# A change to a kernel

A Trainium2 kernel in raw Bass. Each change is traced through the code before it is run; then its result is given, and at the end why.

## The inputs

From the reference program:

~~~python
kernel_name = 'mk_vit_tower_d1_tok_img1024_r4_1ed54f'
~~~

The reference program's inputs, by name, type and shape:

~~~text
x: float32 [64, 3, 224, 224]
L0_tok_W: float32 [768, 256]
L0_attn_in_w: float32 [256, 256]
L0_attn_in_b: float32 [256]
L0_attn_mod_w1: float32 [256, 1024]
L0_attn_mod_b1: float32 [1024]
L0_attn_mod_w2: float32 [1024, 256]
L0_attn_mod_b2: float32 [256]
L0_attn_kernel: float32 [256, 64]
L0_attn_out_w: float32 [256, 256]
L0_attn_out_b: float32 [256]
L0_ffn_base_W: float32 [256, 256]
L0_ffn_base_b: float32 [256]
L0_ffn_shared_A: float32 [16, 256]
L0_ffn_shared_B: float32 [256, 16]
L0_ffn_routed_A: float32 [6, 16, 256]
L0_ffn_routed_B: float32 [6, 256, 16]
L0_ffn_router_W: float32 [6, 256]
L0_ffn_router_b: float32 [6]
~~~

## The kernel

This version passes the check below. Parts that the changes do not touch are left out, as marked.

~~~python
from collections import namedtuple
from contextlib import ExitStack
import numpy as np
import concourse.bass as bass
from concourse import mybir
F32 = mybir.dt.float32
F32R = mybir.dt.float32r
I32 = mybir.dt.int32
U16 = mybir.dt.uint16
ACT = mybir.ActivationFunctionType
ALU = mybir.AluOpType
AX_X = mybir.AxisListType.X
# ... lines 13 to 18 left out
HID = 1024
# ... lines 20 to 26 left out
PAIR = 2
GROUPS = IMAGES // PAIR
GT = PAIR * N_TOK
KT = FLAT // P
DH = DIM // P
HC = HID // P
HALF = N_TOK // 2
NF = HALF + 1
NFP = NF + 1
BANK = 512
TILE = 128
TILES = 3
N_TILES = IMAGES * N_TOK // TILE
ROUNDS = GROUPS + 1
H_SLOTS = 12
X1_RING = 2 * GT
Y_TILES = 5
Y_RING = Y_TILES * TILE
CHUNKS = ((0, 1), (1, 2), (2, 4), (4, 6))
ALONE = 2
ROW = 3 * TILE + DIM
CONSTS = (DIM, DH, DH, HC, TILES * EXPERTS, TILES * EXPERTS * EXPERTS)
RSQRT_MAGIC, RSQRT_K1, RSQRT_K2 = 1595932665.0, 0.703952253, 2.38924456
TINY = 1.1754944e-38
LOG2_E, ROUND, LEAST_EXP, EXP_BIAS, EXP_UNIT = 1.4426950408889634, 1.5 * 2.0 ** 23, -87.0, 127.0, 2.0 ** 23
EXP2_POLY = (0.0001546734499, 0.001340038947, 0.009618036033,
             0.05550327361, 0.2402265108, 0.6931472066)
LN_STEPS = 16
# ... lines 55 to 66 stand in the diff
    return tuple(range(3 * d, min(3 * d + 3, N_TILES)))
def ring_spans(start, n, ring):
    done = 0
    while done < n:
        at = (start + done) % ring
        length = min(n - done, ring - at)
        yield done, at, length
        done += length
def in_range(g):
    return 0 <= g < GROUPS
def tower_program(nc: bass.Bass, first, x_first, x_second, x_third, x_fourth, x_rest, tok_w, in_w, w1, w2, taps_d, out_w,
                  base_wt, shared_d, route_w, routed_bt, consts_d, quad_consts_d, ident_d, dft_d, inverse_d, out):
    ctx = ExitStack()
    with ctx:
        def sb(name, shape, dt=F32):
            return ctx.enter_context(nc.sbuf_tensor(name, shape, dt))
        def sem(name):
            return ctx.enter_context(nc.semaphore(name))
        def pair(name, shape):
            return sb(name + "_h", shape, F32R), sb(name + "_l", shape, F32R)
        tokw_h, tokw_l = pair("tokw", [P, KT, DIM])
        inw_h, inw_l = pair("inw", [P, DH, DIM])
        w1_h, w1_l = pair("w1", [P, DH, HID])
        w2_h, w2_l = pair("w2", [P, HC, DIM])
        outw_h, outw_l = pair("outw", [P, DH, DIM])
        wide_h, wide_l = pair("wide", [P, DH, WIDE])
        routedb_h, routedb_l = pair("routedb", [ROUTED + 1, DIM])
        dft_h, dft_l = pair("dft", [NF, 2, NFP])
# ... lines 95 to 104 left out
        norm2 = sb("norm2", [P, TILES, DIM])
        x1_h, x1_l = pair("x1", [P, DH, X1_RING])
        x2_h, x2_l = pair("x2", [P, DH, TILES * TILE])
        x_proj = sb("x_proj", [P, DH, GT])
        gelu = sb("gelu", [P, HC, GT])
        gelu_h, gelu_l = pair("gelu", [P, HC, GT])
# ... lines 111 to 124 left out
        gate_cmp = norm2[:, :, :].rearrange("p t d -> p (t d)")[:, 0:2 * TILES * EXPERTS * EXPERTS]\
# ... lines 126 to 128 left out
        turned_halves = prod[:, :, :].bitcast(U16).rearrange("p x n -> p (x n)")
        turned_rows = turned_halves.rearrange("p (n m c) -> p n m c", m=DH, c=P)
        turned_halves = turned_halves.rearrange("p (b x n) -> p b x n", b=2, x=2)
        folded_halves = folded[:, :, :, :, :].bitcast(U16).rearrange("p m x i (t b) -> p m b (x i) t", b=2)
        whole = spec_y
        whole_halves = spec_y[:, :, :].bitcast(U16).rearrange("p x (n b) -> p x b n", b=2)
# ... lines 135 to 162 left out
        def quad_norm(t):
            return norm2[:, t, :] if t < TILES else x_proj[:, 0, 0:DIM]
# ... lines 165 to 170 left out
        rows_ps = ctx.enter_context(nc.psum_tensor("rows_ps", [P, 3, BANK], F32))
        rows_flat = rows_ps[:, :, :].rearrange("p b n -> p (b n)")
        def bank(i, use):
            return rotating[:, (USES * i + use) % 3]
        round_routes = rows_ps[:, :, DIM:WIDE]
        quad_out = ((rows_ps[:, 2], bank(GROUPS, OUT)), (rotating[:, 1], rotating[:, 2]))
        quad_turn = (rows_ps[:, 0:2], turn[:, :, :])
        quad_routes = [ps[:, 0:QUAD * ROUTE_COLS].rearrange("p (t c) -> p t c", t=QUAD)
                       for ps in (rows_ps[:, 2], rotating[:, 1])]
        last_inverted = [ps.rearrange("p (i x t) -> p i x t", i=PAIR, x=2) for ps in (rows_ps[:, 1, :], turn[:, 1, :])]
# ... lines 181 to 183 left out
        quad_base = ((rotating[:, 0], rows_ps[:, 0]), (turn[:, 0], turn[:, 1]))
        quad_turned = ((rotating[0:ROUTED, 2, 0:BANK // 2], rotating[0:ROUTED, 2, BANK // 2:BANK]),
                       (rows_ps[0:ROUTED, 1, 0:BANK // 2], rotating[0:ROUTED, 2, 0:BANK // 2]))
# ... lines 187 to 196 left out
        inverse_in = sem("inverse_in")
        quad_consts = sem("quad_consts")
        patches_in = sem("patches_in")
        result_out = sem("result_out")
        clock_ones = sem("clock_ones")
        table_zero = sem("table_zero")
        pad_zero = sem("pad_zero")
        ones_row = sem("ones_row")
        quad_ones_row = sem("quad_ones_row")
        quad_weights = sem("quad_weights")
        tok_w_hi = sem("tok_w_hi")
        weight_hi = sem("weight_hi")
        tok_w_lo = sem("tok_w_lo")
        weight_lo = sem("weight_lo")
        inw_lo = sem("inw_lo")
        w1_lo = sem("w1_lo")
        w2_hi = sem("w2_hi")
        w2_lo = sem("w2_lo")
        dve_first_norm = sem("dve_first_norm")
        dve_first_lo = sem("dve_first_lo")
        setup_mm = sem("setup_mm")
        spectrum_ready = sem("spectrum_ready")
        base_sum = sem("base_sum")
        pe_embed = sem("pe_embed")
        pe_turn_x1 = sem("pe_turn_x1")
        pe_in = sem("pe_in")
        pe_w1 = sem("pe_w1")
        pe_w2 = sem("pe_w2")
# ... lines 225 to 231 stand in the diff
        pe_out = sem("pe_out")
        pe_turn_x2 = sem("pe_turn_x2")
        pe_route = sem("pe_route")
        pe_turn_gated = sem("pe_turn_gated")
        pe_ffn = sem("pe_ffn")
        act_patches_hi = sem("act_patches_hi")
        act_norm1 = sem("act_norm1")
        act_quad_norm = sem("act_quad_norm")
        act_quad_x2 = sem("act_quad_x2")
        act_quad_exp = sem("act_quad_exp")
        act_quad_gated = sem("act_quad_gated")
        dve_quad_h = sem("dve_quad_h")
        dve_quad_norm = sem("dve_quad_norm")
        dve_quad_gated = sem("dve_quad_gated")
        dve_quad_result = sem("dve_quad_result")
        dve_last_fold = sem("dve_last_fold")
        dve_half_spec = sem("dve_half_spec")
        pool_half_spec = sem("pool_half_spec")
        dve_quad_x2 = sem("dve_quad_x2")
        dve_tile_gated = sem("dve_tile_gated")
        QUAD_GATE = 11
        pe_quad_out = sem("pe_quad_out")
        pe_quad_turn = sem("pe_quad_turn")
        pe_quad_routes = sem("pe_quad_routes")
        pe_quad_turned = sem("pe_quad_turned")
        pe_quad_ffn = sem("pe_quad_ffn")
        act_x1_hi = sem("act_x1_hi")
        act_in = sem("act_in")
        act_gelu = sem("act_gelu")
# ... lines 261 to 270 left out
        dve_norm2 = sem("dve_norm2")
# ... lines 272 to 295 left out
        flat_norm2 = norm2[:, :, :].rearrange("p t d -> p (t d)")
# ... lines 297 to 317 left out
        next_rows = [rows_ps[:, 2, 0:DIM], rows_ps[:, 2, DIM:2 * DIM], rows_flat[:, 0:DIM], rows_flat[:, DIM:2 * DIM]]
        def norm1_of(r, t):
            return norm1[:, t, :] if t < TILES else flat_proj[:, 2 * DIM:3 * DIM] if r == 0 else norm2[:, 0, :]
# ... lines 321 to 338 left out
        ORDER = [n for n in splits if n != "w2"]
        LATER = ORDER[2:]
        block = ctx.enter_context(nc.Block())
        @block.sync
        def _(sp):
# ... lines 344 to 353 left out
            def transpose_fold(g):
                for m in range(DH):
# ... lines 356 to 358 left out
                    sp.dma_start_transpose(turned_rows[:, :, m, :], half_rows[:, m]).then_inc(fold_turned, 16)
# ... lines 360 to 387 left out
            for i in range(1, GROUPS):
# ... lines 389 to 395 left out
                if in_range(i - 3):
# ... lines 397 to 405 left out
        def _(pool):
            def split_lo(n):
# ... lines 408 to 410 left out
                ins.then_inc(weight_lo, 1)
# ... lines 412 to 421 left out
            def gelu_lo(g, j):
                pool.wait_ge(act_gelu_hi, 4 * g + j + 1)
                pool.tensor_tensor(gelu_l[:, 2 * j:2 * j + 2, :], gelu[:, 2 * j:2 * j + 2, :],
                                   gelu_h[:, 2 * j:2 * j + 2, :].bitcast(F32), ALU.subtract)\
                    .then_inc(gelu_lo_early, 1)
# ... lines 427 to 462 left out
            for i in range(1, GROUPS):
                mid, tail = i - 1, i - 3
                if i == 1:
                    for n in LATER:
                        split_lo(n)
                else:
                    if in_range(tail):
                        pool.wait_ge(gate_done, tail + 1)
                    gelu_lo(mid, 0)
                    gelu_lo(mid, 1)
# ... lines 473 to 481 left out
            gelu_lo(last, 0)
            gelu_lo(last, 1)
# ... lines 484 to 489 left out
        def _(act):
            def split_hi(n):
# ... lines 492 to 494 left out
                for src, waiting, hi, lo in splits[n]:
                    ins = act.activation(hi, waiting, ACT.Copy)
                ins.then_inc(weight_hi, 1)
            def split_w2_hi(pieces):
                act.wait_ge(weight_in["w2"], 16 * len(splits["w2"]))
                for n in pieces:
                    src, waiting, hi, lo = splits["w2"][n]
                    act.activation(hi, waiting, ACT.Copy).then_inc(w2_hi, 1)
            def patches_hi(r, ks=range(KT)):
# ... lines 504 to 506 left out
                for k in ks:
                    act.activation(patches_h[:, k, 0:n], patches[:, k, 0:n], ACT.Copy).then_inc(act_patches_hi, 1)
            def first_normalise():
                act.wait_ge(dve_ln, LN_STEPS)
                for t in range(2):
                    act.activation(norm1[:, t, :], first_rows[t], ACT.Identity, bias=ln_tmp[:, 1, 0, t:t + 1],
                                   scale=ln_tmp[:, 0, 0, t:t + 1]).then_inc(act_norm1, 1)
            def normalise(r):
# ... lines 515 to 519 left out
                ins.then_inc(act_norm1, 1)
            def first_x1_hi():
                for m in range(DH):
                    act.wait_ge(pe_turn_x1, m + 1)
                    act.activation(x1_h[:, m, 0:BANK], turn[:, m, :], ACT.Copy).then_inc(act_x1_hi, 1)
            def x1_hi(r):
                tiles = intake_tiles(r)
                act.wait_ge(pe_turn_x1, r + 1)
                for off, at, n in ring_spans(tiles[0] * TILE, len(tiles) * TILE, X1_RING):
                    ins = act.activation(x1_h[:, :, at:at + n], turn[:, :, off:off + n], ACT.Copy)
                ins.then_inc(act_x1_hi, 1)
            def project(g, ms):
                for m in ms:
                    act.wait_ge(pe_in, DH * g + m + 1)
                    if m == 0:
                        if g > 0:
                            act.wait_ge(dve_mod, DH * g)
                        else:
                            act.wait_ge(consts_in, 16)
                    act.activation(x_proj[:, m, :], bank(g + 1, IN[m])[:, 0:GT], ACT.Identity,
                                   bias=in_bias[:, m:m + 1]).then_inc(act_in, 1)
            def gelu_tile(g, k):
                act.wait_ge(pe_w1, HC * g + k + 1)
                if g == 0 and k == 3:
                    act.wait_ge(w2_lo, len(splits["w2"]))
                if g > 0 and k in (0, 2):
                    act.wait_ge(gelu_lo_early, 2 * (g - 1) + k // 2 + 1)
                elif g > 0 and k in (4, 6):
                    act.wait_ge(gelu_lo_late, 2 * (g - 1) + k // 2 - 1)
                act.activation(gelu[:, k, :], bank(g + 1, UP[k])[:, 0:GT], ACT.Gelu,
                               bias=b1_bias[:, k:k + 1]).then_inc(act_gelu, 1)
            def gelu_hi(g, j):
                act.wait_ge(act_gelu, HC * g + 2 * j + 2)
                act.activation(gelu_h[:, 2 * j:2 * j + 2, :], gelu[:, 2 * j:2 * j + 2, :], ACT.Copy)\
                    .then_inc(act_gelu_hi, 1)
            def fold_halves(g, m):
                act.wait_ge(pool_fold, DH * g + m + 1)
                if g > 0 and m == 0:
# ... lines 558 to 574 stand in the diff
                act.activation(last_y_sin[:, m], last_inverted[m][:, :, 1, 0:NF], ACT.Copy).then_inc(act_y_sin, 1)
            def y_sine(g):
                for m in range(DH):
                    act.wait_ge(pe_idft, DH * g + m + 1)
                    act.activation(y_sin[:, m], inverted[:, m, :, 1, 0:NF], ACT.Copy).then_inc(act_y_sin, 1)
            def y_hi(g):
                for m in range(DH):
                    act.wait_ge(dve_y, DH * g + m + 1)
                    for off, at, n in ring_spans(g * GT, GT, Y_RING):
                        ins = act.activation(y_h[:, m, at:at + n],
                                             y[:, m].rearrange("p i t -> p (i t)")[:, off:off + n], ACT.Copy)
                    ins.then_inc(act_y_hi, 1)
            def x2_hi(d, ps, hi):
                n = len(output_tiles(d)) * TILE
                for m in range(DH):
                    act.wait_ge(pe_turn_x2, DH * d + m + 1)
                    act.activation(hi[:, m, 0:n], ps[:, m, 0:n], ACT.Copy).then_inc(act_x2_hi, 1)
            def last_fold_hi():
                for x in range(2):
                    act.wait_ge(pe_turn_fold, 1 + DH)
                    act.activation(fold_h[:, x, :], turn[0:NF, x, :], ACT.Copy).then_inc(act_fold_hi, 1)
            def last_y_hi():
                off, at, n = next(ring_spans((GROUPS - 1) * GT, GT, Y_RING))
                for m in range(DH):
                    act.wait_ge(dve_y, DH * (GROUPS - 1) + m + 1)
                    act.activation(y_h[:, m, at:at + n], y[:, m].rearrange("p i t -> p (i t)")[:, off:off + n],
                                   ACT.Copy).then_inc(act_y_hi, 1)
            def quad_normalise(q, ts):
# ... lines 603 to 608 left out
            def first_quad_tokens_out():
                for m in range(DH):
                    act.wait_ge(pe_quad_turn, m + 1)
                    act.activation(quad_x2[0][:, m, :], quad_turn[0][:, m, :], ACT.Copy).then_inc(act_quad_x2, 1)
            def last_quad_tokens_out():
                act.wait_ge(pe_quad_turn, DH + 2)
                act.activation(quad_x2[1][:, :, 2 * TILE:], last_turn[1], ACT.Copy).then_inc(act_quad_x2, 1)
# ... lines 616 to 620 left out
            def first_quad_gated_out():
                act.wait_ge(pe_quad_turned, 1)
                act.activation(quad_gated[0][0:ROUTED, :], rotating[0:ROUTED, 2, :], ACT.Copy)\
                    .then_inc(act_quad_gated, 1)
            def last_quad_gated_out():
                act.wait_ge(pe_quad_turned, 2)
                act.activation(quad_gated[1][0:ROUTED, 0:2 * TILE], quad_turned[1][0], ACT.Copy)\
                    .then_inc(act_quad_gated, 1)
            def gated_hi(d, ps):
                n = len(output_tiles(d)) * TILE
                act.wait_ge(pe_turn_gated, d + 1)
                act.activation(gated_h[0:ROUTED, 0:n], ps[0:ROUTED, 0:n], ACT.Copy).then_inc(act_gated_hi, 1)
            act.wait_ge(table_zero, 1)
            act.activation(gate_small[:, 1, :], gate_small[:, 0, :], ACT.Gelu)
            for n, (a, b) in enumerate(CHUNKS):
                act.wait_ge(first_in[n] if a < ALONE else tok_w_in[n], 16)
                act.activation(tokw_h[:, a:b, :], tokw_wait[n], ACT.Copy).then_inc(tok_w_hi, 1)
                if a >= ALONE:
                    act.wait_ge(first_in[n], 16)
                for k in range(a, b):
                    act.activation(patches_h[:, k, :], first_f[k], ACT.Copy).then_inc(act_patches_hi, 1)
            act.wait_ge(second_in, 16)
            for k in range(KT):
                act.activation(second_h[:, k, :], second_wait[:, k, :], ACT.Copy).then_inc(act_patches_hi, 1)
            split_hi("in_w")
            split_hi("w1")
            first_normalise()
            first_x1_hi()
            act.wait_ge(setup_mm, 2)
            for img in range(PAIR):
                ins = act.activation(spec_k[:, :, img * DIM:(img + 1) * DIM],
                                     rotating[0:NF, 1, :].rearrange("p (c n) -> p c n", c=2), ACT.Copy)
            ins.then_inc(spectrum_ready, 1)
            patches_hi(2, range(KT // 2))
            for i in range(1, GROUPS):
                mid, back, tail = i - 1, i - 2, i - 3
                if in_range(back):
                    fold_halves(back, 0)
                    project(mid, (0,))
                    fold_halves(back, 1)
                    project(mid, (1,))
                else:
                    project(mid, range(DH))
# ... lines 664 to 684 stand in the diff
                gelu_hi(mid, 3)
                if i == 1:
                    for n in LATER:
                        split_hi(n)
                if in_range(back):
                    y_sine(back)
                    y_hi(back)
# ... lines 692 to 700 stand in the diff
            gelu_tile(last, 0)
            gelu_tile(last, 1)
# ... lines 703 to 712 stand in the diff
            gelu_hi(last, 3)
            y_sine(last - 1)
            y_hi(last - 1)
            quad_normalise(0, (2, 3))
            last_fold_hi()
            first_quad_tokens_out()
            act.wait_ge(pe_idft, DH * last + 1)
            y_sine_half(0)
            quad_exp(0)
            act.wait_ge(pe_idft, DH * last + 2)
            y_sine_half(1)
            last_y_hi()
            first_quad_gated_out()
            quad_normalise(1, (2, 3))
            last_quad_tokens_out()
            quad_exp(1)
            last_quad_gated_out()
        @block.vector
        def _(dve):
            def first_rounds_lo():
                for n, (a, b) in enumerate(CHUNKS):
                    dve.wait_ge(tok_w_hi, n + 1)
                    dve.tensor_tensor(tokw_l[:, a:b, :], tokw_wait[n], tokw_h[:, a:b, :].bitcast(F32),
                                      ALU.subtract).then_inc(tok_w_lo, 1)
                    for k in range(a, b):
                        dve.wait_ge(act_patches_hi, k + 1)
                        dve.tensor_tensor(patches_l[:, k, :], first_f[k], patches_h[:, k, :].bitcast(F32),
                                          ALU.subtract).then_inc(dve_first_lo, 1)
# ... lines 741 to 748 left out
            def base_sums():
                dve.wait_ge(setup_mm, 2 + DH)
                dve.wait_ge(weight_in["base"], 16)
                for k in range(DH):
                    dve.tensor_tensor(base_wait[:, k, :], rows_ps[:, 1, k * DIM:(k + 1) * DIM], base_wait[:, k, :],
# ... lines 754 to 760 left out
            def keep_first_h(ts):
                dve.wait_ge(consts_in, 16)
                for t in ts:
                    if t < 2:
                        dve.wait_ge(act_norm1, 2)
# ... lines 766 to 776 left out
            def keep_next_h(n):
                slot = intake_tiles(2)[2 * n]
                if n == 0:
                    dve.wait_ge(act_norm1, 3)
                ps = rows_ps[:, 2 if n == 0 else 0, :].rearrange("p (t d) -> p t d", t=2)
# ... lines 782 to 919 left out
                link(dve.tensor_tensor(flat(1), flat(0), room.thr, ALU.is_gt))
                link(dve.tensor_reduce(room.wide[:, 3], room.cmp[:, 1], AX_X, ALU.add))
                link(dve.scalar_tensor_tensor(out=wide(4), in0=wide(3), scalar=1.5, in1=wide(2), op0=ALU.is_lt,
                                              op1=ALU.mult))
                link(dve.tensor_reduce(small(3), room.wide[:, 4], AX_X, ALU.add))
                link(dve.tensor_scalar(small(4), small(3), GATE_EPS, None, ALU.add))
                link(dve.reciprocal(small(5), small(4)))
                link(dve.tensor_tensor(room.wide[:, 5], room.wide[:, 4], over_experts(small(5), n),
                                       ALU.mult))
                assert done[0] == GATE_STEPS - EXP_STEPS
                hidden = routes[:, 0:n, 0:ROUTED].rearrange("p t (e r) -> p t e r", r=RANK)
                weight = room.wide[:, 5].rearrange("p t (e a) -> p t e a", a=1)\
                    .broadcast_to([P, n, EXPERTS, RANK])
                dve.tensor_tensor(room.gated.rearrange("p t (e r) -> p t e r", r=RANK), hidden, weight,
                                  ALU.mult).then_inc(gate_done, 1)
            def gelu_lo(g, j):
                dve.wait_ge(act_gelu_hi, 4 * g + j + 1)
                dve.tensor_tensor(gelu_l[:, 2 * j:2 * j + 2, :], gelu[:, 2 * j:2 * j + 2, :],
                                  gelu_h[:, 2 * j:2 * j + 2, :].bitcast(F32), ALU.subtract)\
                    .then_inc(gelu_lo_early if j < 2 else gelu_lo_late, 1)
            def modulate(g, m):
                dve.wait_ge(pe_w2, DH * g + m + 1)
                dve.wait_ge(act_in, DH * g + m + 1)
                if g > 0:
                    dve.wait_ge(pool_fold, DH * (g - 1) + m + 1)
                elif m == 0:
                    dve.wait_ge(inverse_in, 16)
                    dve.wait_ge(weight_lo, len(LATER))
# ... lines 948 to 956 stand in the diff
                dve.tensor_tensor(fold_l[:, :, :], rows[0:NF, :, :], fold_h[:, :, :].bitcast(F32),
                                  ALU.subtract).then_inc(dve_fold_lo, 1)
            def real_products(g):
                dve.wait_ge(pe_dft, g + 1)
                if g == 0:
                    dve.wait_ge(spectrum_ready, 1)
                dve.tensor_tensor(spec_y[0:NF, 0, :], turn[0:NF, 0, :], spec_k[:, 0, :], ALU.mult)
                dve.tensor_tensor(prod[0:NF, 0, :], turn[0:NF, 1, :], spec_k[:, 1, :], ALU.mult)
            def imaginary_products(g):
                dve.tensor_tensor(spec_y[0:NF, 1, :], turn[0:NF, 1, :], spec_k[:, 0, :], ALU.mult)
                dve.tensor_tensor(prod[0:NF, 1, :], turn[0:NF, 0, :], spec_k[:, 1, :], ALU.mult).then_inc(dve_spec, 1)
            def spectrum_of_y(g):
                dve.wait_ge(dve_spec, 3 * g + 1)
                dve.tensor_tensor(spec_y[0:NF, 0, :], spec_y[0:NF, 0, :], prod[0:NF, 0, :], ALU.subtract)\
                    .then_inc(dve_spec, 1)
                dve.tensor_tensor(spec_y[0:NF, 1, :], spec_y[0:NF, 1, :], prod[0:NF, 1, :], ALU.add)\
                    .then_inc(dve_spec, 1)
            def whole_y(g):
                for m in range(DH):
                    dve.wait_ge(act_y_sin, DH * g + m + 1)
                    dve.tensor_tensor(y[:, m, :, 0:NF], inverted[:, m, :, 0, 0:NF], y_sin[:, m], ALU.add)
                    dve.tensor_tensor(y[:, m, :, NF:N_TOK], inverted[:, m, :, 0, HALF - 1:0:-1],
                                      y_sin[:, m, :, HALF - 1:0:-1], ALU.subtract).then_inc(dve_y, 1)
            def y_lo(g):
                for m in range(DH):
                    dve.wait_ge(act_y_hi, DH * g + m + 1)
                    for off, at, n in ring_spans(g * GT, GT, Y_RING):
                        ins = dve.tensor_tensor(y_l[:, m, at:at + n],
# ... lines 985 to 996 left out
            def x2_lo(d, ps, hi, lo):
                n = len(output_tiles(d)) * TILE
                for m in range(DH):
                    dve.wait_ge(act_x2_hi, DH * d + m + 1)
                    dve.tensor_tensor(lo[:, m, 0:n], ps[:, m, 0:n], hi[:, m, 0:n].bitcast(F32), ALU.subtract)\
                        .then_inc(dve_x2_lo, 1)
# ... lines 1003 to 1121 left out
            def quad_finish(q, n):
                dve.wait_ge(pe_quad_ffn, 2 * q + n + 1)
                hs = pair_slots(q, n)
                dve.tensor_tensor(hs, quad_base[q][n].rearrange("p (t d) -> p t d", t=2), hs, ALU.add)\
                    .then_inc(dve_quad_result, 1)
            def finish(d, rows):
                tiles = output_tiles(d)
                slot, n = tiles[0] % H_SLOTS, len(tiles)
                dve.wait_ge(pe_ffn, d + 1)
                hs = h_sb[:, slot, :]
                dve.tensor_tensor(hs, rows[:, 0, 0:DIM], hs, ALU.add).then_inc(dve_first_row, 1)
                hs = h_sb[:, slot + 1:slot + n, :]
                dve.tensor_tensor(hs, rows[:, 1:n, 0:DIM], hs, ALU.add).then_inc(dve_result, 1)
            dve.memset(y_h[:, 0, 0:BANK].bitcast(F32), 1.0).then_inc(clock_ones, 1)
            first_rounds_lo()
            split_inw()
            stats = stats1(0)
            layer_norm_scales(0, stats, slice(0, 2), 2)
            half_normalise(0)
            keep_first_h((3, 0))
            first_x1_lo()
            dve.wait_ge(pe_embed, 4)
            keep_first_h((1, 2))
            split_w2()
            for i in range(1, GROUPS):
                mid, back, tail = i - 1, i - 2, i - 3
                if in_range(tail):
                    gate_range(tail, round_routes, round_room)
# ... lines 1150 to 1168 stand in the diff
                    y_lo(back)
                if i == 1:
                    base_sums()
                stats = stats1(i + 1)
                if i > 1:
                    keep_h(i + 1)
                if in_range(back):
                    add_mixer(back, rows_ps[:, 2], bank(i, OUT)[:, 0:DIM])
                    stats = stats2(back, 1)
                if in_range(back):
                    layer_norm_scales(i, stats, slice(0, 2), TILES)
                else:
                    layer_norm_scales(i, stats, slice(0, 2), 2)
                    half_normalise(2)
# ... lines 1183 to 1196 stand in the diff
            gate_exp(last - 2, round_room)
            gate(GATE_STEPS * (last - 2) + EXP_STEPS, round_routes, round_room)
            real_products(last - 1)
            gated_lo(last - 2, bank(GROUPS, TURN_GATED))
            imaginary_products(last - 1)
            gelu_lo(last, 2)
            spectrum_of_y(last - 1)
            gelu_lo(last, 3)
            finish(last - 2, rows_ps)
            whole_y(last - 1)
            y_lo(last - 1)
            dve.wait_ge(dve_y_lo, DH * last)
            modulate(last, 0)
            quad_mixer(0, 0, 0)
            quad_stats(0, 0, 0)
            quad_mixer(0, 1, 1)
            stats = quad_stats(0, 1, 1)
            layer_norm_scales(GROUPS, stats, slice(0, 2), 2)
            modulate(last, 1)
            last_fold()
            quad_normalise(0, (0, 1))
            last_fold_lo()
            half_products(0)
            half_products(1)
            quad_logits(0)
            whole_y_half(0)
            quad_ranks(0)
            whole_y_half(1)
# ... lines 1225 to 1244 left out
        def _(pe):
# ... lines 1246 to 1274 left out
            def embed(r, t):
                pe.wait_ge(pool_patches_lo, KT * (r - 1))
                for k in range(KT):
                    ins = embed_block(rows_flat[:, t * DIM:(t + 1) * DIM], patches_h, patches_l, t, k)
                if t > 0:
                    ins.then_inc(pe_embed, 2 if r == 2 else 1)
            def turn_x1(r):
                pe.wait_ge(act_norm1, max(r + 1, 2))
# ... lines 1283 to 1290 left out
            def turn_x2(d, ps, norm):
                if d < GROUPS:
                    pe.wait_ge(dve_norm2, d + 1)
                for m in range(DH):
                    for t in range(len(output_tiles(d))):
                        ins = pe.transpose(ps[:, m, t * TILE:(t + 1) * TILE], norm[:, t, m * P:(m + 1) * P],
                                           ident[:, :])
                    ins.then_inc(pe_turn_x2, 1)
# ... lines 1299 to 1302 left out
            def shared_products():
                pe.wait_ge(shared_in, 16)
                for k in range(DH):
                    pe.matmul(rows_ps[:, 1, k * DIM:(k + 1) * DIM], shared_a_sb[:, k * P:(k + 1) * P],
                              shared_bt_sb, start=True, stop=True).then_inc(setup_mm, 1)
            def project(g):
                x1 = slice((g % 2) * GT, (g % 2) * GT + GT)
                pe.wait_ge(dve_x1_lo, g + 2)
                for m in range(DH):
                    if m == 1:
                        pe.wait_ge(dve_mod, DH * g - 1)
                    for c in range(DH):
                        ins = mm3(bank(g + 1, IN[m])[:, 0:GT], inw_h[:, c, m * P:(m + 1) * P],
# ... lines 1316 to 1318 left out
            def first_project():
                x1 = slice(0, GT)
                for c in range(DH):
                    pe.wait_ge(dve_x1_lo, c + 1)
                    for m in range(DH):
                        ins = mm3(bank(1, IN[m])[:, 0:GT], inw_h[:, c, m * P:(m + 1) * P],
# ... lines 1325 to 1328 left out
            def mlp_up(g, k):
                x1 = slice((g % 2) * GT, (g % 2) * GT + GT)
                for c in range(DH):
                    ins = mm3(bank(g + 1, UP[k])[:, 0:GT], w1_h[:, c, k * P:(k + 1) * P],
                              w1_l[:, c, k * P:(k + 1) * P], x1_h[:, c, x1], x1_l[:, c, x1], c == 0, c == DH - 1)
                ins.then_inc(pe_w1, 1)
            def mlp_down(g, m, cs):
                if g == 0 and m == 0:
                    pe.wait_ge(w2_lo, len(splits["w2"]))
                for c in cs:
                    if m == 0 and c in (0, 2):
                        pe.wait_ge(gelu_lo_early, 2 * g + c // 2 + 1)
                    elif m == 0 and c in (4, 6):
                        pe.wait_ge(gelu_lo_late, 2 * g + c // 2 - 1)
                    ins = mm3(bank(g + 1, DOWN[m])[:, 0:GT], w2_h[:, c, m * P:(m + 1) * P],
                              w2_l[:, c, m * P:(m + 1) * P], gelu_h[:, c, :], gelu_l[:, c, :],
                              c == 0, c == HC - 1)
                if cs[-1] == HC - 1:
                    ins.then_inc(pe_w2, 1)
            def base_route(d, rows, hi, lo):
                pe.wait_ge(dve_x2_lo, DH * d + DH)
                for t in range(len(output_tiles(d))):
                    toks = slice(t * TILE, (t + 1) * TILE)
                    for c in range(DH):
                        ins = mm3(rows[:, t, 0:WIDE], hi[:, c, toks], lo[:, c, toks], wide_h[:, c, :],
                                  wide_l[:, c, :], c == 0, c == DH - 1)
                ins.then_inc(pe_route, 1)
            def turn_gated(d, ps):
                pe.wait_ge(gate_done, d + 1)
                for t in range(len(output_tiles(d))):
                    ins = pe.transpose(ps[0:ROUTED, t * TILE:(t + 1) * TILE], gated[:, t, :], ident[:, :])
                ins.then_inc(pe_turn_gated, 1)
            def routed(d, rows):
                pe.wait_ge(dve_gated_lo, d + 1)
                if d == 0:
                    pe.wait_ge(ones_row, 2)
                for t in range(len(output_tiles(d))):
                    toks = slice(t * TILE, (t + 1) * TILE)
                    ins = mm3(rows[:, t, 0:DIM], gated_h[:, toks], gated_l[:, toks], routedb_h[:, :],
                              routedb_l[:, :], False, True, onto_read=True)
                ins.then_inc(pe_ffn, 1)
# ... lines 1370 to 1500 left out
                              c == 0, c == DH - 1)
                return ins
            def mixer_tiles(d, two, one):
                tiles = output_tiles(d)
                mixer_out(tiles[0], two[:, 0:DIM])
                mixer_out(tiles[1], two[:, DIM:2 * DIM]).then_inc(pe_out, 1)
                if len(tiles) == 3:
                    mixer_out(tiles[2], one).then_inc(pe_out, 1)
            ones = y_h[:, 0, 0:BANK]
            pe.wait_ge(clock_ones, 1)
            keep_clock(rotating[:, 2], 7, ones)
            first_tiles()
            second_tile(0, first_rows[3]).then_inc(pe_embed, 1)
            second_tile(1, next_rows[0])
            pe.wait_ge(setup_in, 16)
            spectrum_products()
            pe.wait_ge(third_in, 16)
            third_tile((0, 1))
            pe.wait_ge(ident_in, 16)
            turn_x1(0)
            third_tile(range(2, KT)).then_inc(pe_embed, 1)
            for i in range(1, GROUPS):
                mid, back, tail = i - 1, i - 2, i - 3
                if i == 1:
                    pe.wait_ge(inw_lo, 1)
                    pe.wait_ge(dve_first_h, 1)
                    first_project()
# ... lines 1528 to 1539 stand in the diff
                pe.wait_ge(act_in, DH * mid + 1)
                mlp_up(mid, 1)
                pe.wait_ge(act_in, DH * mid + 2)
                mlp_up(mid, 2)
# ... lines 1544 to 1565 stand in the diff
                    pe.wait_ge(dve_first_h, 4)
                    shared_products()
                if i == 2:
# ... lines 1569 to 1600 stand in the diff
            pe.wait_ge(act_in, DH * last + 1)
            mlp_up(last, 1)
            pe.wait_ge(act_in, DH * last + 2)
            mlp_up(last, 2)
# ... lines 1605 to 1619 stand in the diff
            inverse_dft(last - 1)
            mlp_down(last, 0, range(2, HC))
            pe.wait_ge(act_gelu, HC * last + 8)
            pe.wait_ge(dve_result, last - 1)
            pe.wait_ge(dve_y_lo, DH * last)
            first_quad_out()
            mlp_down(last, 1, range(HC))
            pe.wait_ge(dve_y, DH * last)
            free = rotating[:, 1]
            pe.wait_ge(dve_mod, DH * last + 1)
            keep_clock(free, 2)
            last_turn_fold()
            first_quad_turn_x2()
            keep_clock(free, 1)
            last_dft()
            first_quad_routes()
            quad_base_products(0, (0,))
            pe.wait_ge(pool_half_spec, 2)
            last_inverse_dft(0)
            pe.wait_ge(dve_half_spec, 3)
            last_inverse_dft(1)
            pe.wait_ge(dve_mod, DH * last + 2)
            last_quad_out()
            quad_base_products(0, (1, 2))
            pe.wait_ge(dve_quad_h, 3)
            for t in range(QUAD):
                ins = quad_turn_gated(0, t)
            ins.then_inc(pe_quad_turned, 1)
# ... lines 1648 to 1678 left out
    earlier = np.tril(np.ones((EXPERTS, EXPERTS)), -1) * -TINY
# ... lines 1680 to 1739 left out
~~~

## The check

Each version is built for the chip and then run in the instruction-level simulator with its race detector on. The run must end, and the outputs must be finite and agree with the reference within bounds. A version can fail by a data race, a semaphore race, a deadlock, NaN or inf, wrong values, a read of memory that it has not written, or a refusal by the build. The simulator fills memory that was never written with NaN and refuses most reads of bytes that still belong to an earlier tile.

## Change 1, to the kernel above

~~~diff
--- before.py
+++ after.py
@@ -55,12 +55,12 @@
 GATE_STEPS = 25
 RANGE_STEPS = 7
 EXP_STEPS = 14
-IN, UP, TURN_GATED, OUT, DOWN = (0, 1), (2, 3, 4, 5, 6, 7, 9, 10), 8, 11, (12, 13)
+IN, UP, TURN_GATED, OUT, DOWN = (0, 1), (2, 3, 4, 5, 7, 8, 9, 10), 6, 11, (12, 13)
 USES = 14
 QUAD = 4
 QUADS = (tuple(range(N_TILES - 2 * QUAD, N_TILES - QUAD)), tuple(range(N_TILES - QUAD, N_TILES)))
 GateRoom = namedtuple("GateRoom", "n wide small cmp thr bias gated")
-TURN_AT = 5
+TURN_X2_AT, TURN_X1_AT = 3, 5
 def intake_tiles(r):
     return {0: (0, 1, 2, 3), 2: (4, 5, 6, 7)}[r] if r < 3 else (3 * r - 1, 3 * r, 3 * r + 1)
 def output_tiles(d):
@@ -225,7 +225,6 @@
         pe_turn_fold = sem("pe_turn_fold")
         act_halves = sem("act_halves")
         fold_turned = sem("fold_turned")
-        act_whole = sem("act_whole")
         dve_whole = sem("dve_whole")
         pe_dft = sem("pe_dft")
         pe_idft = sem("pe_idft")
@@ -558,17 +557,12 @@
                     act.wait_ge(pe_idft, DH * g)
                 act.activation(halves[:, m, :, :, 0:NF], folded_halves[:, m, :, :, 0:NF],
                                ACT.Copy).then_inc(act_halves, 1)
-            def sine_whole(g):
-                act.wait_ge(fold_turned, 32 * (g + 1))
-                act.activation(whole_halves[0:NF, 1], turned_halves[0:NF, :, 1, :],
-                               ACT.Copy).then_inc(act_whole, 1)
             def fold_hi(g):
                 if g == GROUPS - 2:
                     act.wait_ge(pe_turn_fold, 1)
                     rows = turn[0:NF, :, :]
                 else:
-                    act.wait_ge(act_whole, g + 1)
-                    act.wait_ge(dve_whole, g + 1)
+                    act.wait_ge(dve_whole, 2 * g + 2)
                     rows = whole[0:NF, :, :]
                 act.activation(fold_h[:, :, :], rows, ACT.Copy).then_inc(act_fold_hi, 1)
             def y_sine_half(m):
@@ -664,21 +658,19 @@
                 if i == 1:
                     split_w2_hi(range(len(splits["w2"])))
                 gelu_tile(mid, 0)
-                if in_range(back):
-                    sine_whole(back)
                 gelu_tile(mid, 1)
                 if i == 1:
                     patches_hi(2, range(KT // 2, KT))
+                gelu_hi(mid, 0)
                 gelu_tile(mid, 2)
-                gelu_hi(mid, 0)
                 gelu_tile(mid, 3)
-                gelu_tile(mid, 4)
                 if in_range(tail):
                     gated_hi(tail, bank(i, TURN_GATED))
                 if in_range(back):
                     fold_hi(back)
+                gelu_tile(mid, 4)
+                gelu_hi(mid, 1)
                 gelu_tile(mid, 5)
-                gelu_hi(mid, 1)
                 gelu_tile(mid, 6)
                 gelu_hi(mid, 2)
                 gelu_tile(mid, 7)
@@ -692,9 +684,9 @@
                 if i + 2 < ROUNDS:
                     patches_hi(i + 2)
                 normalise(i + 1)
-                x1_hi(i + 1)
                 if in_range(back):
                     x2_hi(back, rows_ps, x2_h)
+                x1_hi(i + 1)
             last = GROUPS - 1
             project(last, range(DH))
             fold_hi(last - 1)
@@ -703,10 +695,10 @@
             gelu_hi(last, 0)
             gelu_tile(last, 2)
             gelu_tile(last, 3)
+            gated_hi(last - 2, bank(GROUPS, TURN_GATED))
             gelu_tile(last, 4)
             gelu_hi(last, 1)
             gelu_tile(last, 5)
-            gated_hi(last - 2, bank(GROUPS, TURN_GATED))
             gelu_hi(last, 2)
             gelu_tile(last, 6)
             gelu_tile(last, 7)
@@ -948,9 +940,10 @@
                 dve.scalar_tensor_tensor(out=modulated[:, m, :, :].rearrange("p a t -> p (a t)"),
                                          in0=bank(g + 1, DOWN[m])[:, 0:GT], scalar=b2_bias[:, m:m + 1],
                                          in1=x_proj[:, m, :], op0=ALU.add, op1=ALU.mult).then_inc(dve_mod, 1)
-            def cosine_whole(g):
+            def join_fold(g):
                 dve.wait_ge(fold_turned, 32 * (g + 1))
-                dve.tensor_copy(whole_halves[0:NF, 0], turned_halves[0:NF, :, 0, :]).then_inc(dve_whole, 1)
+                for x in range(2):
+                    dve.tensor_copy(whole_halves[0:NF, x], turned_halves[0:NF, :, x, :]).then_inc(dve_whole, 1)
             def fold_lo(g):
                 dve.wait_ge(act_fold_hi, g + 1)
                 rows = turn if g == GROUPS - 2 else whole
@@ -1150,19 +1143,19 @@
                     gate_exp(tail, round_room)
                     gate(GATE_STEPS * tail + EXP_STEPS, round_routes, round_room)
                 if in_range(back):
-                    cosine_whole(back)
+                    join_fold(back)
                 if in_range(tail):
                     gated_lo(tail, bank(i, TURN_GATED))
                 if in_range(back):
                     fold_lo(back)
                 if in_range(tail):
                     finish(tail, rows_ps)
-                for j in range(0 if i == 1 else 2, 3):
-                    gelu_lo(mid, j)
                 if in_range(back):
                     real_products(back)
                     imaginary_products(back)
                     spectrum_of_y(back)
+                for j in range(0 if i == 1 else 2, 3):
+                    gelu_lo(mid, j)
                 gelu_lo(mid, 3)
                 if in_range(back):
                     whole_y(back)
@@ -1183,14 +1176,14 @@
                 if in_range(back):
                     normalise(back, norm2, 1)
                 modulate(mid, 0)
+                if in_range(back):
+                    x2_lo(back, rows_ps, x2_h, x2_l)
                 if i == 1:
                     keep_next_h(1)
                 x1_lo(i + 1)
                 if i == 1:
                     keep_next_h(0)
                 modulate(mid, 1)
-                if in_range(back):
-                    x2_lo(back, rows_ps, x2_h, x2_l)
             last = GROUPS - 1
             fold_lo(last - 1)
             gate_range(last - 2, round_routes, round_room)
@@ -1528,12 +1521,9 @@
                     pe.wait_ge(w1_lo, 2)
                     pe.wait_ge(spectrum_ready, 1)
                 else:
+                    if in_range(tail):
+                        base_route(tail, rows_ps, x2_h, x2_l)
                     project(mid)
-                if in_range(back):
-                    if back == 0:
-                        pe.wait_ge(weight_lo, len(LATER))
-                if in_range(tail):
-                    base_route(tail, rows_ps, x2_h, x2_l)
                 if in_range(mid - 1):
                     pe.wait_ge(dve_mod, DH * mid)
                 mlp_up(mid, 0)
@@ -1544,22 +1534,23 @@
                 pe.wait_ge(act_gelu, HC * mid + 1)
                 mlp_up(mid, 3)
                 pe.wait_ge(act_gelu, HC * mid + 2)
+                if in_range(tail):
+                    turn_gated(tail, bank(i, TURN_GATED))
+                pe.wait_ge(act_gelu, HC * mid + 3)
                 if i == 1:
                     pe.wait_ge(w1_lo, 3)
                 mlp_up(mid, 4)
-                pe.wait_ge(act_gelu, HC * mid + 3)
+                pe.wait_ge(act_gelu, HC * mid + 4)
                 mlp_up(mid, 5)
-                pe.wait_ge(act_gelu, HC * mid + 4)
-                if in_range(tail):
-                    turn_gated(tail, bank(i, TURN_GATED))
-                pe.wait_ge(act_gelu, HC * mid + 5)
-                mlp_up(mid, 6)
                 if in_range(tail):
                     routed(tail, rows_ps)
-                pe.wait_ge(act_gelu, HC * mid + 6)
-                mlp_up(mid, 7)
+                if back == 0:
+                    pe.wait_ge(weight_lo, len(LATER))
                 if in_range(back):
                     dft(back)
+                mlp_up(mid, 6)
+                pe.wait_ge(act_gelu, HC * mid + 5)
+                mlp_up(mid, 7)
                 if in_range(tail):
                     pe.wait_ge(dve_first_row, tail + 1)
                 if i == 1:
@@ -1569,32 +1560,36 @@
                     pe.wait_ge(base_sum, DH)
                     pe.wait_ge(dve_next_h, 2)
                 embed(i + 1, 0)
-                embed(i + 1, 1)
                 if in_range(back):
                     inverse_dft(back)
+                embed(i + 1, 1)
                 if in_range(tail):
                     pe.wait_ge(dve_result, tail + 1)
                 if i > 1:
                     embed(i + 1, 2)
+                pe.wait_ge(act_gelu, HC * mid + 6)
                 if in_range(back):
                     pe.wait_ge(dve_y_lo, DH * back + DH)
                     mixer_tiles(back, rows_ps[:, 2], bank(i, OUT)[:, 0:DIM])
                 pe.wait_ge(act_gelu, HC * mid + 7)
                 mlp_down(mid, 0, range(HC))
                 pe.wait_ge(act_gelu, HC * mid + 8)
-                turn_at = 2 if i == 1 else TURN_AT
-                mlp_down(mid, 1, range(turn_at))
-                if i >= 2:
+                turn_at = 2 if i == 1 else TURN_X1_AT
+                if in_range(back):
+                    mlp_down(mid, 1, range(TURN_X2_AT))
+                    pe.wait_ge(act_norm1, i + 2)
+                    turn_x2(back, rows_ps, norm2)
+                    mlp_down(mid, 1, range(TURN_X2_AT, turn_at))
                     pe.wait_ge(dve_y, DH * back + DH)
                     pe.wait_ge(dve_h, i - 1)
+                else:
+                    mlp_down(mid, 1, range(turn_at))
                 turn_x1(i + 1)
                 mlp_down(mid, 1, range(turn_at, HC))
-                if in_range(back):
-                    turn_x2(back, rows_ps, norm2)
             last = GROUPS - 1
+            base_route(last - 2, rows_ps, x2_h, x2_l)
             project(last)
             turn_fold(last - 1)
-            base_route(last - 2, rows_ps, x2_h, x2_l)
             pe.wait_ge(dve_mod, DH * last)
             mlp_up(last, 0)
             dft(last - 1)
@@ -1605,15 +1600,14 @@
             pe.wait_ge(act_gelu, HC * last + 1)
             mlp_up(last, 3)
             pe.wait_ge(act_gelu, HC * last + 2)
+            turn_gated(last - 2, bank(GROUPS, TURN_GATED))
+            pe.wait_ge(act_gelu, HC * last + 3)
             mlp_up(last, 4)
-            pe.wait_ge(act_gelu, HC * last + 3)
+            pe.wait_ge(act_gelu, HC * last + 4)
             mlp_up(last, 5)
-            pe.wait_ge(act_gelu, HC * last + 4)
-            turn_gated(last - 2, bank(GROUPS, TURN_GATED))
+            routed(last - 2, rows_ps)
+            mlp_up(last, 6)
             pe.wait_ge(act_gelu, HC * last + 5)
-            mlp_up(last, 6)
-            pe.wait_ge(act_gelu, HC * last + 6)
-            routed(last - 2, rows_ps)
             mlp_up(last, 7)
             pe.wait_ge(act_gelu, HC * last + 7)
             mlp_down(last, 0, (0, 1))
~~~

### Trace

1. The diff, in order.
- Constants: `UP` becomes 2,3,4,5,7,8,9,10, and `TURN_GATED` moves from 8 to 6. `TURN_AT` splits into 3 and 5.
- `act_whole` and ACT's `sine_whole` go. `fold_hi` waits `dve_whole >= 2g+2`.
- ACT round: `gelu_hi(mid,0)` precedes tile 2, `gated_hi`/`fold_hi` precede tile 4, and `x2_hi` precedes `x1_hi`. In the ending, `gated_hi` precedes tile 4.
- DVE: `join_fold` copies both halves into `whole` (= `spec_y`). Spectrum work precedes `gelu_lo`, and `x2_lo` precedes `x1_lo`.
- PE: `base_route` precedes `project`. `turn_gated` follows up3 and `routed` follows up5. `dft` precedes up6, `inverse_dft` precedes `embed(i+1,1)`, and `turn_x2` sits inside `mlp_down(mid,1)`. The ending follows suit.

2. Rotating PSUM banks: `(14*i+use) % 3`, so use u takes over the bank of use u-3. PE order is now 0,1,2,3,4,5,6,7,...,13, matching the numbers.
- Up3 (5) follows up0 (2): `act_gelu` +1. Gated (6) follows up1 (3): +2.
- Up4 (7) follows up2 (4): +3. Up5 (8) follows up3 (5): +4.
- Up6 (9) follows gated (6): `routed` comes first and waits `dve_gated_lo, d+1`. With no tail (i=1,2) use 6 is empty and the predecessor is up1, covered by +4.
- Up7 (10) follows up4: +5. OUT (11) follows up5: the new +6 wait.
- DOWN0 (12) follows up6: +7. DOWN1 (13) follows up7: +8.
- The next round's IN and up0 keep their `dve_x1_lo` and `dve_mod` waits.

The gated bank has two readers, ACT and DVE. The body of `gated_lo` is left out, so its own wait on ACT cannot be quoted; its order after `gated_hi` is not altered. Every other reuse is closed by a printed wait.

3. The same rotation in the ending: gated after +2, up4 after +3, up5 after +4, `routed`, up6, +5, up7, then +7 and `mlp_down(last,0,(0,1))`. `USES` and OUT are unchanged, so `quad_out` picks the same banks. This agrees with step 2.

4. Does `join_fold` replace `sine_whole` fully? For g=0 `dve_whole` reaches 2, and `fold_hi(0)` waits 2. For g=1 it reaches 4 and the wait is 4. The last g in the loop is GROUPS-3, with 2(GROUPS-3)+2. Group GROUPS-2 takes the `turn` branch, and `join_fold` is not called for it. Shapes are `[NF, b, n]` on both sides for x=0 and x=1, U16 in SBUF, the form DVE already used for x=0. The removed ACT wait on `fold_turned` is made by DVE. Could `spec_y` still be read from the previous group? DVE passed `whole_y(g-1)`, which waits `act_y_sin`, behind `pe_idft`. That product uses the earlier spectrum, so its source has been consumed; the split lines themselves are not shown. Later, `real_products` overwrites `spec_y` and `prod` after `pe_dft`. The body of `dft` is not shown; its dependence on the fold is unchanged.

5. `turn_x2(back, rows_ps, norm2)` now runs before `turn_x1`. It writes rows banks 0 and 1, 384 columns each. Those banks held `embed(i+1, 0..2)`. Do readers remain? ACT's `normalise(i+1)` is covered by the new `pe.wait_ge(act_norm1, i + 2)`: `first_normalise` gives 2 and `normalise(2)` makes 3 at i=1, so `normalise(i+1)` makes i+2. DVE's `stats1(i+1)` and `keep_h(i+1)` precede `normalise(back, norm2, 1)` on DVE, and `turn_x2` waits `dve_norm2, d+1`. The `dve_h, i-1` wait now comes after the transposes. Does that uncover `keep_h`? The Trainium skill's PSUM page calls VectorE's queue strict FIFO, and its VectorE page says the next op does not start until the pipe empties; `add_mixer` and the LayerNorm steps also lie between. The later `dve_norm2` increment therefore lies after that read. The bank accumulating `mlp_down(mid,1)` is in `rotating`, so a start flag in `rows_ps` leaves its bits alone.

6. Early `base_route(tail)` overwrites all three rows banks. Banks 0 and 1 hold x2 turns, read by `x2_hi` then `x2_lo`; `pe.wait_ge(dve_x2_lo, DH * d + DH)` covers both. Bank 2 was read by `add_mixer`, earlier on DVE than `x2_lo`. `routed` accumulates with start False onto these columns; between the two, PE writes only rotating banks. First trip is i=3, tail 0; `weight_lo` was met at i=2, before `dft(0)`. The gate scratch aliases `norm2`, but gating needs the new route, which PE issues after the transposes.

7. Is there a waiting cycle? For a middle round: PE issues up3, then needs `gate_done`; DVE's gate needs only routes issued earlier. ACT after tile 3 takes `gated_hi` (PE turn issued after +2), then `fold_hi` (DVE `join_fold` after gate). DVE takes `gated_lo`, then `fold_lo`. PE issues up4 at +3 and up5 at +4, both before ACT's stop, then `routed` and `dft`. DVE `finish` and products proceed; ACT reaches tile 4 without needing up6. `gelu_lo(mid,2)`, now after the spectrum, needs `gelu_hi` 2, behind up6, which follows `dft`. No loop appears.

8. End of a round: PE issues down0, three chunks, `turn_x2`, two chunks, `turn_x1`, the rest. ACT does `normalise`, `x2_hi`, `x1_hi`; DVE does `modulate(mid,0)`, `x2_lo`, `x1_lo`, `modulate(mid,1)`. The orders match, and `modulate(mid,0)` needs only down0. At i=1 there is no back and the old split at 2 stands. In the ending DVE's `real_products(last-1)` precedes `gated_lo`; `dft(last-1)` is issued after up0, well before `routed`, so nothing blocks.

9. `gelu_hi(mid,0)` now precedes tile 2. It waits `act_gelu` 8g+2, and tile 1 needed `pe_w1`, which PE raises after the earlier `mlp_down`. TensorE matmuls complete in program order by the skill's account, so `gelu_h` is free. At g=0 it stood before tile 3's `w2_lo` wait already.

10. `embed(i+1,0)` writes bank 0 after `dve_first_row`; `embed(i+1,1)` stays in bank 0, and `embed(i+1,2)` in bank 1 after `dve_result`. `inverse_dft` between them needs DVE products that follow nothing it blocks.

11. Weighing: no fault stands. The riskiest new access is the early `turn_x2` over embed rows, closed by `pe.wait_ge(act_norm1, i + 2)` with `dve_norm2`. Residual doubt lies in omitted uses of `dve_whole` and the unseen bodies of `gated_lo` and `dft`. The forecast is a pass.

Verdict before the run: it passes the check (chance of passing: 86 in 100).

### Result

The version passed the check. It also gave the right result on a Trainium2 chip.

## Why change 1 passed

A near version failed with a data race:

~~~text
PsumBankConflict: PSUM bank conflict (core 0): PE WRITE(rows_ps) and the earlier Activation READ(rows_ps) both use PSUM bank 5, partitions 0-31, and nothing orders them: the earlier instruction is Activation instruction #94 and engine PE is only synchronized with Activation instructions through #86.
Prior Instruction I-1371 : ACT Activation out=[dt.float32@norm1_set+256:[[768, 128], [1, 256]]] in=[dt.float32@rows_ps_set+256:[[1536, 128], [1, 256]], dt.float32@ln_tmp_set+7:[[90, 128], [1, 1]], dt.float32@ln_tmp_set+1:[[90, 128], [1, 1]], 0] func=ActivationFunctionType.Identity 
[cut]
~~~

From that version to this one:

~~~diff
--- before.py
+++ after.py
@@ -1578,5 +1578,5 @@
                 if in_range(back):
                     mlp_down(mid, 1, range(TURN_X2_AT))
-                    pe.wait_ge(act_norm1, i + 1)
+                    pe.wait_ge(act_norm1, i + 2)
                     turn_x2(back, rows_ps, norm2)
                     mlp_down(mid, 1, range(TURN_X2_AT, turn_at))
~~~

The easiest place to break is the moved `turn_x2(back, rows_ps, norm2)`. It writes banks 0 and 1 of `rows_ps` while ACT's `normalise(i + 1)` may still be reading the embedded rows there.

The code's own counting settles it. `first_normalise` raises `act_norm1` by 2 and each `normalise` by 1, so `normalise(2)` at i=1 makes 3 and `normalise(i + 1)` makes i+2. `pe.wait_ge(act_norm1, i + 2)` therefore waits for this round's reads. The `dve_norm2` wait inside `turn_x2` counts DVE work, and no printed line makes it cover ACT.

The near version waited for i+1, which the previous round's `normalise(i)` already meets. Its message fits: an ACT Identity activation reads `rows_ps` at element 256 with `ln_tmp` operands and writes `norm1`, as instruction #94, while PE is synchronized only through #86. The PE instruction is cut; it is likely a transpose of `turn_x2`, the write directly behind the differing line. Before the change `turn_x2` followed `turn_x1(i + 1)`, whose `pe.wait_ge(act_norm1, max(r + 1, 2))` with r = i+1 gave the same i+2.

By the Trainium skill's PSUM page, two engines on one bank and quadrant at once collide on the chip. The near version on a chip: not run.

The trace in hindsight. The forecast was right, and step 5 decided it: its recount of `act_norm1` to i+2 names the exact line on which the near version differs.

Two side claims are false. Step 5 says "the next op does not start until the pipe empties"; the skill's VectorE page adds that a next op which is not held starts earlier. Step 8 says "`modulate(mid,0)` needs only down0"; it also waits `act_in` and, for g > 0, `pool_fold`. Neither changes the outcome.

The bank map in step 2 and the `dve_whole` counts in step 4 recount correctly. Steps 2, 4 and 11 left `gated_lo` and `dft` open because their bodies are left out. The pass settles those doubts for the simulator, and one right chip result agrees.

To carry over. When a PSUM write is moved ahead of a step whose semaphore wait also protected it, recount the semaphore of each reading engine to the increment at or after the current round's last read on that engine, since a lower threshold can be met before that read; where the semaphore rises once per round, as `act_norm1` does, a threshold one lower is met by the previous round.
